# A change to a kernel

A Trainium2 kernel in raw Bass. Each change is traced through the code before it is run; then its result is given, and at the end why.

## The inputs

From the reference program:

~~~python
kernel_name = 'mk_dlrm_tower_d1_rec_r8_109c0c'
~~~

The reference program's inputs, by name, type and shape:

~~~text
dense_ctx: float32 [512, 16]
ids: int32 [512, 32]
tbl_0: float32 [125000, 64]
tbl_1: float32 [1250, 64]
tbl_2: float32 [1250, 64]
tbl_3: float32 [1000, 64]
tbl_4: float32 [1250, 64]
tbl_5: float32 [1000, 64]
tbl_6: float32 [125000, 64]
tbl_7: float32 [1000, 64]
tbl_8: float32 [125000, 64]
tbl_9: float32 [1000, 64]
tbl_10: float32 [1000, 64]
tbl_11: float32 [1000, 64]
tbl_12: float32 [1250, 64]
tbl_13: float32 [1250, 64]
tbl_14: float32 [1250, 64]
tbl_15: float32 [1250, 64]
tbl_16: float32 [12500, 64]
tbl_17: float32 [12500, 64]
tbl_18: float32 [1000, 64]
tbl_19: float32 [1000, 64]
tbl_20: float32 [1250, 64]
tbl_21: float32 [1250, 64]
tbl_22: float32 [12500, 64]
tbl_23: float32 [12500, 64]
tbl_24: float32 [1250, 64]
tbl_25: float32 [12500, 64]
tbl_26: float32 [1250, 64]
tbl_27: float32 [1000, 64]
tbl_28: float32 [1250, 64]
tbl_29: float32 [1000, 64]
tbl_30: float32 [1000, 64]
tbl_31: float32 [1000, 64]
W_top1: float32 [208, 512]
b_top1: float32 [512]
W_top2: float32 [512, 256]
b_top2: float32 [256]
W_top3: float32 [256, 1]
L0_rec_W1: float32 [128, 1024]
L0_rec_b1: float32 [128]
L0_rec_W2: float32 [128, 2048]
L0_rec_b2: float32 [128]
~~~

## The kernel

This version passes the check below.

~~~python
from collections import namedtuple
from contextlib import ExitStack
import concourse.bass as bass
from concourse import mybir
ALU = mybir.AluOpType
ACT = mybir.ActivationFunctionType
F32 = mybir.dt.float32
F32R = mybir.dt.float32r
I32 = mybir.dt.int32
P = 128
BANK = 512
B, F, D = 512, 32, 64
NC = 2
N = NC * BANK
UB = N // D
U = B // UB
Q = P // F
NG = UB // Q
T1 = 4
A_ARR, B_ARR = 4, 4
HG, MG = 64 // A_ARR, F // B_ARR
T2 = A_ARR * B_ARR
L1T = 1 + T1
PER = L1T + T2
FAR = "far"
FORM1 = ((0, 1), (FAR,), (2, 3))
MULT1 = (0, 1, 2, FAR, 3)
STEPS = len(FORM1) + T2 // 2
RING = 8
SPLIT = ((4, 5), (7,), (10, 11), (12, 13))
RESTS = (4, 5, 6, 7)
XF = F // 2
XC = P // (NC * XF)
XK = 3 * XF
GRING = 2
HI = 1 + len(SPLIT)
CTX = 16
N1, N2 = 512, 256
HEAD_PARTS = (slice(0, B - 2 * UB), slice(B - 2 * UB, B))
HEAD_LOADS = 6
def build(nc, ids, offs, table, w1a, w1b, w1x, minus, b1, w2, b2, wt1z1, wt1z2, bt1, wt2, bt2, wt3, ctxT, out):
    rows = nc.dram_tensor("rows", (U, 2 * F, N), F32, kind="Internal").ap()
    def fields(offset, dims):
        return bass.AP(rows.tensor, offset * N, [[2 * F * N, U]] + [[s * N, n] for s, n in dims] + [[1, N]])
    rep_src = fields(0, [(0, Q), (1, F)])
    roll_src = [fields(4 * t, [(1, Q), (1, F)]) for t in range(T1)]
    x_src = [[bass.AP(rows.tensor, side * XF * N + c * BANK, [[2 * F * N, U], [0, XC], [N, XF], [1, BANK]])
              for c in range(NC)] for side in range(2)]
    b_src = [fields(MG * j, [(0, HG), (1, MG)]) for j in range(B_ARR)]
    store_dst = [bass.AP(rows.tensor, copy * F * N, [[2 * F * N, U], [NG * D, Q], [N, F], [1, NG * D]]) for copy in range(2)]
    ctx = ExitStack()
    with ctx:
        def sb(name, shape, dt=F32):
            return ctx.enter_context(nc.sbuf_tensor(name, shape, dt))
        def pb(name, shape):
            return ctx.enter_context(nc.psum_tensor(name, shape, F32))
        def sem(name):
            return ctx.enter_context(nc.semaphore(name))
        ids_sb = sb("ids_sb", [P, U * NG], I32)
        offs_sb = sb("offs_sb", [P, 1], I32)
        idx = sb("idx", [P, U * NG], I32)
        idx_now = sb("idx_now", [P, 2, NG], I32)
        gathered = [sb(f"gathered{g}", [P, NG * D]) for g in range(2)]
        rep = sb("rep", [P, N])
        roll = sb("roll", [P, T1, N])
        x_sides = sb("x_sides", [P, 2, BANK])
        hb = sb("hb", [P, B_ARR, N])
        xa = [sb(f"xa{i}", [P, N]) for i in range(A_ARR)]
        x1 = sb("x1", [P, N])
        feat1 = sb("feat1", [P, T1, N])
        feat2 = sb("feat2", [P, RING, N])
        feat_x = sb("feat_x", [P, BANK])
        part_x = sb("part_x", [P, BANK], F32R)
        split_x = sb("split_x", [P, BANK], F32R)
        part = sb("part", [P, GRING, 2, N], F32R)
        rest = sb("rest", [P, GRING, 2, N], F32R)
        w1_sb = sb("w1_sb", [P, T1, P])
        w1b_sb = sb("w1b_sb", [P, T1, P])
        w1x_sb = sb("w1x_sb", [P, 2, P])
        w1x_sum = sb("w1x_sum", [P, P])
        w1x_part = sb("w1x_part", [P, P], F32R)
        w1x_split = sb("w1x_split", [P, P], F32R)
        minus_sb = sb("minus_sb", [P, 2])
        w2_sb = sb("w2_sb", [P, T2, P])
        w2_part = sb("w2_part", [P, T2, P], F32R)
        w2_rest = sb("w2_rest", [P, T2, P], F32R)
        b1_sb, b2_sb = sb("b1_sb", [P, 1]), sb("b2_sb", [P, 1])
        wt1z1_sb, wt1z2_sb = sb("wt1z1_sb", [P, N1]), sb("wt1z2_sb", [P, N1])
        bt1_sb = sb("bt1_sb", [P, N1 // P])
        wt2_sb = sb("wt2_sb", [P, N1 // P, N2])
        bt2_sb = sb("bt2_sb", [P, N2 // P])
        wt3_sb = sb("wt3_sb", [P, N2 // P])
        z1_now, z2_now = sb("z1_now", [P, UB]), sb("z2_now", [P, UB])
        z1, z2 = sb("z1", [P, B]), sb("z2", [P, B])
        t1 = sb("t1", [P, N1 // P, B])
        t2 = sb("t2", [P, N2 // P, B])
        y_sb = sb("y_sb", [1, B])
        x1_ps = pb("x1_ps", [P, N])
        top2_ps = x1_ps[:, 0:N2 // P * B].rearrange("p (n b) -> p n b", b=B)
        x2_ps = pb("x2_ps", [P, N])
        head_ps = pb("head_ps", [P, N1 // P, B])
        y_ps = x2_ps[0:1, 0:B]
        s_ids, s_idx, s_idx_now = sem("s_ids"), sem("s_idx"), sem("s_idx_now")
        s_gather, s_store = [[sem(f"{n}{g}") for g in range(2)] for n in ("s_gather", "s_store")]
        s_store_first = sem("s_store_first")
        s_w1, s_w2, s_bias, s_head = sem("s_w1"), sem("s_w2"), sem("s_bias"), sem("s_head")
        s_ctx = sem("s_ctx")
        s_rep, s_x_sides = sem("s_rep"), sem("s_x_sides")
        s_roll = [sem(f"s_roll{t}") for t in range(T1)]
        s_hb = [sem(f"s_hb{j}") for j in range(B_ARR)]
        s_xa = [sem(f"s_xa{i}") for i in range(A_ARR)]
        s_w1_ready, s_w2_part, s_w2_rest = sem("s_w1_ready"), sem("s_w2_part"), sem("s_w2_rest")
        s_feat = sem("s_feat")
        s_part = sem("s_part")
        s_rest = sem("s_rest")
        s_tile = sem("s_tile")
        s_x1, s_x2 = sem("s_x1"), sem("s_x2")
        s_z1, s_z2 = sem("s_z1"), sem("s_z2")
        s_top1, s_t1, s_top2, s_t2 = sem("s_top1"), sem("s_t1"), sem("s_top2"), sem("s_t2")
        s_y_ps, s_y, s_out = sem("s_y_ps"), sem("s_y"), sem("s_out")
        def stored(pair, g):
            return (pair + g) * 32
        At = namedtuple("At", "tile step split")
        start = At(0, 0, 0)
        def at1(turn):
            return At(turn * PER + L1T, turn * STEPS + len(FORM1), turn * HI + 1)
        def at2(turn):
            return At(turn * PER + 2 * L1T, turn * STEPS + 2 * len(FORM1), turn * HI + 2)
        end = at1(U - 1)
        block = ctx.enter_context(nc.Block())
        @block.gpsimd
        def _(pool):
            def gather(u, g):
                nc.gpsimd.tensor_copy(idx_now[:, g], idx[:, bass.ds(u * NG, NG)]).then_inc(s_idx_now, 1)
                pool.wait_ge(s_idx_now, u + 1)
                pool.nop(nofuse=True)
                for n in range(NG):
                    pool.indirect_dma_start(
                        gathered[g][:, n * D:(n + 1) * D], None, table,
                        bass.IndirectOffsetOnAxis(ap=idx_now[:, g, n:n + 1], axis=0)).then_inc(s_gather[g], 16)
            def store(pair, g):
                pool.wait_ge(s_gather[g], (pair + 1) * (16 * NG))
                pool.nop(nofuse=True)
                for dst in store_dst:
                    pool.dma_start(dst[pair * 2 + g], gathered[g][:]).then_inc(s_store[g], 16)
            pool.wait_ge(s_ids, 32)
            nc.gpsimd.tensor_tensor(idx[:], ids_sb[:], offs_sb[:].to_broadcast([P, U * NG]), ALU.add).then_inc(s_idx, 1)
            pool.wait_ge(s_idx, 1)
            gather(0, 0)
            gather(1, 1)
            store(0, 1)
            pool.wait_ge(s_store_first, 32)
            gather(2, 0)
            pool.wait_ge(s_store[1], 32)
            gather(3, 1)
            for g in range(2):
                store(1, g)
            with pool.Fori(2, U // 2) as pair:
                for g in range(2):
                    pool.wait_ge(s_store[g], stored(pair - 1, g))
                    gather(pair * 2 + g, g)
                for g in range(2):
                    store(pair, g)
        @block.sync
        def _(sp):
            def load_layer1(unit, pair, g, before=None):
                if before is None:
                    sp.wait_ge(s_store_first, 32)
                    sp.dma_start(rep[:], rep_src[unit]).then_inc(s_rep, 16)
                else:
                    sp.wait_ge(s_store[g], stored(pair, g))
                    sp.nop(nofuse=True)
                for n, tiles in enumerate(FORM1):
                    if before is not None:
                        sp.wait_ge(s_feat, before.step + n + 1)
                        sp.nop(nofuse=True)
                        if n == len(FORM1) - 1:
                            sp.dma_start(rep[:], rep_src[unit]).then_inc(s_rep, 16)
                    if tiles == (FAR,):
                        for side in range(2):
                            for c in range(NC):
                                half = slice(c * XC * XF, (c + 1) * XC * XF)
                                sp.dma_start(x_sides[half, side], x_src[side][c][unit]).then_inc(s_x_sides, 16)
                    else:
                        for t in tiles:
                            sp.dma_start(roll[:, t, :], roll_src[t][unit]).then_inc(s_roll[t], 16)
            def load_b(unit, j):
                sp.dma_start(hb[:, j, :], b_src[j][unit]).then_inc(s_hb[j], 16)
            def load_a(i):
                src = x1[i:i + (HG - 1) * MG + 1:MG]
                sp.dma_start(xa[i][:], src.unsqueeze(1).to_broadcast([HG, MG, N])).then_inc(s_xa[i], 16)
            def turn(t, pair=None, g=0):
                if pair is not None:
                    load_layer1(t + 2, pair, g, at1(t))
                step = at2(t).step
                sp.wait_ge(s_x1, t + 2)
                sp.nop(nofuse=True)
                for i in range(A_ARR - 1):
                    sp.wait_ge(s_feat, step + B_ARR // 2 * (i + 1))
                    load_a(i)
                for j in range(B_ARR):
                    if j % 2 == 0:
                        sp.wait_ge(s_feat, step + (T2 - B_ARR + j) // 2 + 1)
                        sp.nop(nofuse=True)
                    load_b(t + 1, j)
                load_a(A_ARR - 1)
            sp.dma_start(ids_sb[:], ids).then_inc(s_ids, 16)
            sp.dma_start(offs_sb[:], offs).then_inc(s_ids, 16)
            sp.dma_start(w1_sb[:], w1a).then_inc(s_w1, 16)
            sp.dma_start(w1b_sb[:], w1b).then_inc(s_w1, 16)
            sp.dma_start(w1x_sb[:], w1x).then_inc(s_w1, 16)
            sp.dma_start(minus_sb[:], minus).then_inc(s_w1, 16)
            sp.dma_start(b1_sb[:], b1).then_inc(s_bias, 16)
            sp.dma_start(b2_sb[:], b2).then_inc(s_bias, 16)
            sp.dma_start(w2_sb[:], w2).then_inc(s_w2, 16)
            sp.wait_ge(s_gather[0], 16 * NG)
            for dst in store_dst:
                sp.dma_start(dst[0], gathered[0][:]).then_inc(s_store_first, 16)
            load_layer1(0, 0, 0)
            load_layer1(1, 0, 1, start)
            for j in range(B_ARR - 1):
                load_b(0, j)
            sp.wait_ge(s_x1, 1)
            load_a(0)
            load_b(0, B_ARR - 1)
            for i in range(1, A_ARR):
                load_a(i)
            for dst, src in ((wt1z1_sb, wt1z1), (wt1z2_sb, wt1z2), (bt1_sb, bt1),
                             (wt2_sb, wt2), (bt2_sb, bt2), (wt3_sb, wt3)):
                sp.dma_start(dst[:], src).then_inc(s_head, 16)
            with sp.Fori(0, U // 2 - 1) as pair:
                for g in range(2):
                    turn(pair * 2 + g, pair + 1, g)
            turn(U - 2)
            sp.wait_ge(s_y, 1)
            sp.dma_start(out.rearrange("b o -> o b"), y_sb[:]).then_inc(s_out, 16)
            sp.wait_ge(s_out, 16)
        @block.vector
        def _(dve):
            def form_rest(dst, value, rounded, group):
                dve.wait_ge(s_part, group + 1)
                nc.vector.tensor_tensor(dst, value, rounded.bitcast(F32), ALU.subtract).then_inc(s_rest, 1)
            def split_rows(dst, value, rounded, column):
                return nc.vector.scalar_tensor_tensor(dst, rounded.bitcast(F32), minus_sb[:, column:column + 1],
                                                      value, ALU.mult, ALU.add)
            def layer1(unit, at, before=None):
                dve.wait_ge(s_rep, (unit + 1) * 16)
                for n, tiles in enumerate(FORM1):
                    if tiles == (FAR,):
                        dve.wait_ge(s_x_sides, (unit + 1) * (16 * 2 * NC))
                        out, a, b = feat_x[:], x_sides[:, 0], x_sides[:, 1]
                    else:
                        for t in tiles:
                            dve.wait_ge(s_roll[t], (unit + 1) * 16)
                        pair = slice(tiles[0], tiles[0] + 2)
                        out, a, b = feat1[:, pair, :], rep[:].unsqueeze(1).to_broadcast([P, 2, N]), roll[:, pair, :]
                    if before is not None and tiles == (FAR,):
                        dve.wait_ge(s_rest, before.split + 1)
                    elif before is not None:
                        dve.wait_ge(s_tile, before.tile + MULT1.index(tiles[-1]) + 1)
                    nc.vector.tensor_tensor(out, a, b, ALU.mult).then_inc(s_feat, 1)
                dve.wait_ge(s_feat, at.step + FORM1.index((FAR,)) + 1)
                dve.wait_ge(s_part, at.split + 1)
                if before is not None:
                    dve.wait_ge(s_tile, before.tile + MULT1.index(FAR) + 1)
                split_rows(split_x[:], feat_x[:], part_x[:], 1).then_inc(s_rest, 1)
            def layer2(unit, at, before=None):
                def rest_of(k):
                    q, n = SPLIT[k][0], len(SPLIT[k])
                    form_rest(rest[:, k % GRING, 0:n, :], feat2[:, q % RING:q % RING + n, :],
                              part[:, k % GRING, 0:n, :], at.split + k)
                for q in range(0, T2, 2):
                    i, j = divmod(q, B_ARR)
                    if j == 0:
                        dve.wait_ge(s_xa[i], (unit + 1) * 16)
                    if i == 0:
                        dve.wait_ge(s_hb[j], (unit + 1) * 16)
                        dve.wait_ge(s_hb[j + 1], (unit + 1) * 16)
                    if q >= RING:
                        dve.wait_ge(s_tile, at.tile + q + 1 - RING + 1)
                    elif before is not None:
                        dve.wait_ge(s_tile, before.tile + T2 + q + 1 - RING + 1)
                    slot = q % RING
                    nc.vector.tensor_tensor(feat2[:, slot:slot + 2, :], xa[i][:].unsqueeze(1).to_broadcast([P, 2, N]),
                                            hb[:, j:j + 2, :], ALU.mult).then_inc(s_feat, 1)
                    for k, after in enumerate(RESTS):
                        if after == q // 2:
                            rest_of(k)
            dve.wait_ge(s_w1, 64)
            nc.vector.tensor_tensor(w1_sb[:], w1_sb[:], w1b_sb[:], ALU.add).then_inc(s_w1_ready, 1)
            nc.vector.tensor_tensor(w1x_sum[:], w1x_sb[:, 0], w1x_sb[:, 1], ALU.add).then_inc(s_w1_ready, 1)
            dve.wait_ge(s_w1_ready, 2)
            nc.vector.tensor_copy(w1x_part[:], w1x_sum[:]).then_inc(s_w1_ready, 1)
            dve.wait_ge(s_w1_ready, 3)
            split_rows(w1x_split[:], w1x_sum[:], w1x_part[:], 0).then_inc(s_w1_ready, 1)
            dve.wait_ge(s_w2, 16)
            nc.vector.tensor_copy(w2_part[:], w2_sb[:]).then_inc(s_w2_part, 1)
            dve.wait_ge(s_w2_part, 1)
            nc.vector.tensor_tensor(w2_rest[:], w2_sb[:], w2_part[:].bitcast(F32), ALU.subtract).then_inc(s_w2_rest, 1)
            layer1(0, start)
            layer1(1, at1(0), start)
            layer2(0, at2(0))
            with dve.Fori(1, U - 1) as t:
                layer1(t + 1, at1(t), at1(t - 1))
                layer2(t, at2(t), at2(t - 1))
            layer2(U - 1, end, at2(U - 2))
            dve.wait_ge(s_y_ps, len(HEAD_PARTS))
            nc.vector.tensor_copy(y_sb[:], y_ps).then_inc(s_y, 1)
        @block.scalar
        def _(act):
            def round_x(at, before=None):
                act.wait_ge(s_feat, at.step + FORM1.index((FAR,)) + 1)
                if before is not None:
                    act.wait_ge(s_rest, before.split + 1)
                nc.scalar.activation(part_x[:], feat_x[:], ACT.Copy).then_inc(s_part, 1)
            def round_part(k, at, before=None):
                q, n = SPLIT[k][0], len(SPLIT[k])
                act.wait_ge(s_feat, at.step + q // 2 + 1)
                if k >= GRING:
                    act.wait_ge(s_tile, at.tile + SPLIT[k - GRING][-1] + 1)
                elif before is not None:
                    act.wait_ge(s_tile, before.tile + SPLIT[k - GRING][-1] + 1)
                nc.scalar.activation(part[:, k % GRING, 0:n, :], feat2[:, q % RING:q % RING + n, :],
                                     ACT.Copy).then_inc(s_part, 1)
            def relu_sums(samples, src, bias, dst, sums, done):
                for b in samples:
                    last = nc.scalar.activation(dst[:, b * D:(b + 1) * D], src[:, b * D:(b + 1) * D], ACT.Relu,
                                                bias=bias[:], accum_out=sums[:, b:b + 1])
                if UB - 1 in samples:
                    last.then_inc(done, 1)
            def keep(sums, kept, unit, read, done):
                act.wait_ge(read, unit + 1)
                nc.scalar.activation(kept[:, bass.ds(unit * UB, UB)], sums[:], ACT.Copy).then_inc(done, 1)
            def drain1(samples, unit, at, first=False):
                if 0 in samples:
                    act.wait_ge(s_tile, at.tile + L1T)
                    if not first:
                        act.wait_ge(s_z1, unit)
                        for i in range(A_ARR):
                            act.wait_ge(s_xa[i], unit * 16)
                relu_sums(samples, x2_ps if first else x1_ps, b1_sb, x1, z1_now, s_x1)
            def drain2(unit, at, first=False):
                act.wait_ge(s_tile, at.tile + T2)
                if not first:
                    act.wait_ge(s_z2, unit)
                relu_sums(range(UB), x2_ps, b2_sb, x2_ps, z2_now, s_x2)
                keep(z2_now, z2, unit, s_x2, s_z2)
            def turn(t, before1, before2=None):
                round_x(at1(t), before1)
                if before2 is not None:
                    drain2(t - 1, before2)
                drain1(range(8), t + 1, at1(t))
                round_part(0, at2(t), before2)
                drain1(range(8, UB), t + 1, at1(t))
                for k in range(1, len(SPLIT)):
                    round_part(k, at2(t), before2)
                keep(z1_now, z1, t + 1, s_x1, s_z1)
            def relu_top1(h):
                cols = HEAD_PARTS[h]
                for n in range(N1 // P):
                    act.wait_ge(s_top1, h * (N1 // P) + n + 1)
                    nc.scalar.activation(t1[:, n, cols], head_ps[:, n, cols], ACT.Relu,
                                         bias=bt1_sb[:, n:n + 1]).then_inc(s_t1, 1)
            def relu_top2(h):
                cols = HEAD_PARTS[h]
                for n in range(N2 // P):
                    act.wait_ge(s_top2, h * (N2 // P) + n + 1)
                    nc.scalar.activation(t2[:, n, cols], top2_ps[:, n, cols], ACT.Relu,
                                         bias=bt2_sb[:, n:n + 1]).then_inc(s_t2, 1)
            act.wait_ge(s_bias, 32)
            round_x(start)
            drain1(range(UB), 0, start, first=True)
            keep(z1_now, z1, 0, s_x1, s_z1)
            turn(0, start)
            with act.Fori(1, U - 1) as t:
                turn(t, at1(t - 1), at2(t - 1))
            act.wait_ge(s_z1, U)
            act.dma_start(z1[0:(CTX - 1) * MG + 1:MG], ctxT).then_inc(s_ctx, 16)
            drain2(U - 2, at2(U - 2))
            for k in range(len(SPLIT)):
                round_part(k, end, at2(U - 2))
            relu_top1(0)
            drain2(U - 1, end)
            relu_top2(0)
            relu_top1(1)
            relu_top2(1)
        @block.tensor
        def _(pe):
            def chunks(ps, w, x, start, stop):
                for c in range(NC):
                    last = nc.tensor.matmul(ps[:, c * BANK:(c + 1) * BANK], w, x[:, c * BANK:(c + 1) * BANK],
                                            start=start, stop=stop)
                return last
            def chunks_x(ps, start, stop):
                for c in range(NC):
                    held = slice(c * XC * XF, c * XC * XF + XK)
                    last = nc.tensor.matmul(ps[:, c * BANK:(c + 1) * BANK], w1x_split[held], split_x[held],
                                            start=start, stop=stop)
                return last
            def layer1(unit, at, ps):
                for n, t in enumerate(MULT1):
                    start, stop = n == 0, n == L1T - 1
                    if t == FAR:
                        pe.wait_ge(s_rest, at.split + 1)
                        chunks_x(ps, start, stop).then_inc(s_tile, 1)
                    else:
                        step, = [k for k, tiles in enumerate(FORM1) if t in tiles]
                        pe.wait_ge(s_feat, at.step + step + 1)
                        chunks(ps, w1_sb[:, t, :], feat1[:, t, :], start, stop).then_inc(s_tile, 1)
            def layer2(unit, at, first=False):
                if not first:
                    pe.wait_ge(s_x2, unit)
                whole = [q for q in range(T2) if not any(q in group for group in SPLIT)]
                for q in range(T2):
                    for k, group in enumerate(SPLIT):
                        if q != group[0]:
                            continue
                        pe.wait_ge(s_part, at.split + k + 1)
                        for n, g in enumerate(group):
                            chunks(x2_ps, w2_part[:, g, :], part[:, k % GRING, n, :], g == 0, False)
                            chunks(x2_ps, w2_rest[:, g, :], part[:, k % GRING, n, :], False, False)
                        pe.wait_ge(s_rest, at.split + k + 1)
                        for n, g in enumerate(group):
                            chunks(x2_ps, w2_part[:, g, :], rest[:, k % GRING, n, :],
                                   False, g == T2 - 1).then_inc(s_tile, 1)
                    if q in whole:
                        pe.wait_ge(s_feat, at.step + q // 2 + 1)
                        chunks(x2_ps, w2_sb[:, q, :], feat2[:, q % RING, :], q == 0, q == T2 - 1).then_inc(s_tile, 1)
            pe.wait_ge(s_w1_ready, 4)
            layer1(0, start, x2_ps)
            layer1(1, at1(0), x1_ps)
            pe.wait_ge(s_w2_rest, 1)
            pe.wait_ge(s_x1, 1)
            layer2(0, at2(0), first=True)
            with pe.Fori(1, U - 1) as t:
                pe.wait_ge(s_x1, t + 1)
                layer1(t + 1, at1(t), x1_ps)
                layer2(t, at2(t))
            def top1(h, units):
                cols = HEAD_PARTS[h]
                pe.wait_ge(s_z2, units)
                for n in range(N1 // P):
                    w = slice(n * P, (n + 1) * P)
                    nc.tensor.matmul(head_ps[:, n, cols], wt1z1_sb[:, w], z1[:, cols], start=True, stop=False)
                    nc.tensor.matmul(head_ps[:, n, cols], wt1z2_sb[:, w], z2[:, cols],
                                     start=False, stop=True).then_inc(s_top1, 1)
            def top2(h):
                cols = HEAD_PARTS[h]
                for n in range(N2 // P):
                    for k in range(N1 // P):
                        if n == 0:
                            pe.wait_ge(s_t1, h * (N1 // P) + k + 1)
                        last = nc.tensor.matmul(top2_ps[:, n, cols], wt2_sb[:, k, n * P:(n + 1) * P],
                                                t1[:, k, cols], start=k == 0, stop=k == N1 // P - 1)
                    last.then_inc(s_top2, 1)
            def top3(h):
                cols = HEAD_PARTS[h]
                for k in range(N2 // P):
                    pe.wait_ge(s_t2, h * (N2 // P) + k + 1)
                    last = nc.tensor.matmul(y_ps[:, cols], wt3_sb[:, k:k + 1], t2[:, k, cols],
                                            start=k == 0, stop=k == N2 // P - 1)
                last.then_inc(s_y_ps, 1)
            pe.wait_ge(s_head, 16 * HEAD_LOADS)
            pe.wait_ge(s_ctx, 16)
            top1(0, U - 2)
            layer2(U - 1, end)
            top2(0)
            top1(1, U)
            top3(0)
            top2(1)
            top3(1)
def kernel(**inputs):
    import numpy as np
    import concourse.bacc as bacc
    from concourse.bass_utils import run_bass_kernel_spmd
    x = {k: np.ascontiguousarray(v) for k, v in inputs.items()}
    tables = [x[f"tbl_{f}"] for f in range(F)]
    starts = np.cumsum([0] + [t.shape[0] for t in tables[:-1]]).astype(np.int32)
    f = np.arange(F)
    order = np.array([(r % MG % 4) * HG + r // MG + (64 if r % MG >= 4 else 0) for r in range(P)])
    w1 = x["L0_rec_W1"].reshape(P, F, F)[order]
    shift = np.arange(Q * T1).reshape(T1, Q)
    to = (f[None, None, :] + shift[:, :, None]) % F
    frm = np.broadcast_to(f, to.shape)
    w1a = w1[:, frm, to].transpose(2, 3, 1, 0).reshape(P, T1, P)
    w1b = w1[:, to, frm].transpose(2, 3, 1, 0).reshape(P, T1, P).copy()
    w1b[:F, 0] = 0.0
    low, high = f[:XF], f[XF:]
    w1x = np.stack([w1[:, low, high].T, w1[:, high, low].T], axis=1)
    copy = np.arange(P) // XF % XC
    w2 = x["L0_rec_W2"].reshape(P, A_ARR, HG, B_ARR, MG).transpose(2, 4, 1, 3, 0).reshape(P, T2, P)
    top1 = x["W_top1"]
    direct = order >= 64
    wt1z1 = np.zeros((P, N1), top1.dtype)
    wt1z1[direct] = top1[order[direct] - 64]
    wt1z1[0:(CTX - 1) * MG + 1:MG] = top1[64 + P:]
    arrays = {
        "ids": x["ids"].reshape(U, Q, NG, F).transpose(1, 3, 0, 2).reshape(P, U * NG),
        "offs": np.tile(starts, Q).reshape(P, 1),
        "table": np.concatenate(tables, axis=0),
        "w1a": w1a, "w1b": w1b, "w1x": np.tile(w1x, (NC * XC, 1, 1)),
        "minus": np.where(copy[:, None] == np.array([1, 2]), -1.0, 0.0).astype(np.float32),
        "b1": x["L0_rec_b1"][order].reshape(P, 1),
        "w2": w2, "b2": x["L0_rec_b2"].reshape(P, 1),
        "wt1z1": wt1z1, "wt1z2": top1[64:64 + P],
        "bt1": x["b_top1"].reshape(N1 // P, P).T,
        "wt2": x["W_top2"].reshape(N1 // P, P, N2).transpose(1, 0, 2),
        "bt2": x["b_top2"].reshape(N2 // P, P).T,
        "wt3": x["W_top3"].reshape(N2 // P, P).T,
        "ctxT": x["dense_ctx"].T,
    }
    nc = bacc.Bacc("TRN2", target_bir_lowering=False, num_devices=1)
    feed, aps = {}, []
    for name, a in arrays.items():
        a = np.ascontiguousarray(a)
        feed["in_" + name] = a
        aps.append(nc.dram_tensor("in_" + name, a.shape, mybir.dt.from_np(a.dtype), kind="ExternalInput").ap())
    aps.append(nc.dram_tensor("out_y", (B, 1), F32, kind="ExternalOutput").ap())
    build(nc, *aps)
    return run_bass_kernel_spmd(nc, [feed], core_ids=[0]).results[0]["out_y"]
~~~

## The check

Each version is built for the chip and then run in the instruction-level simulator with its race detector on. The run must end, and the outputs must be finite and agree with the reference within bounds. A version can fail by a data race, a semaphore race, a deadlock, NaN or inf, wrong values, a read of memory that it has not written, or a refusal by the build. The simulator fills memory that was never written with NaN and refuses most reads of bytes that still belong to an earlier tile.

## Change 1, to the kernel above

~~~diff
--- before.py
+++ after.py
@@ -26,6 +26,7 @@
 FORM1 = ((0, 1), (FAR,), (2, 3))
 MULT1 = (0, 1, 2, FAR, 3)
 STEPS = len(FORM1) + T2 // 2
+FIRST = tuple(t for tiles in FORM1 for t in tiles)
 RING = 8
 SPLIT = ((4, 5), (7,), (10, 11), (12, 13))
 RESTS = (4, 5, 6, 7)
@@ -110,6 +111,7 @@
         s_hb = [sem(f"s_hb{j}") for j in range(B_ARR)]
         s_xa = [sem(f"s_xa{i}") for i in range(A_ARR)]
         s_w1_ready, s_w2_part, s_w2_rest = sem("s_w1_ready"), sem("s_w2_part"), sem("s_w2_rest")
+        s_first = sem("s_first")
         s_feat = sem("s_feat")
         s_part = sem("s_part")
         s_rest = sem("s_rest")
@@ -123,9 +125,9 @@
         At = namedtuple("At", "tile step split")
         start = At(0, 0, 0)
         def at1(turn):
-            return At(turn * PER + L1T, turn * STEPS + len(FORM1), turn * HI + 1)
+            return At(turn * PER + L1T, turn * STEPS, turn * HI + 1)
         def at2(turn):
-            return At(turn * PER + 2 * L1T, turn * STEPS + 2 * len(FORM1), turn * HI + 2)
+            return At(turn * PER + 2 * L1T, turn * STEPS + len(FORM1), turn * HI + 2)
         end = at1(U - 1)
         block = ctx.enter_context(nc.Block())
         @block.gpsimd
@@ -172,8 +174,11 @@
                     sp.nop(nofuse=True)
                 for n, tiles in enumerate(FORM1):
                     if before is not None:
-                        sp.wait_ge(s_feat, before.step + n + 1)
-                        sp.nop(nofuse=True)
+                        if before is start:
+                            sp.wait_ge(s_first, FIRST.index(tiles[-1]) + 1)
+                        else:
+                            sp.wait_ge(s_feat, before.step + n + 1)
+                            sp.nop(nofuse=True)
                         if n == len(FORM1) - 1:
                             sp.dma_start(rep[:], rep_src[unit]).then_inc(s_rep, 16)
                     if tiles == (FAR,):
@@ -243,27 +248,36 @@
             def split_rows(dst, value, rounded, column):
                 return nc.vector.scalar_tensor_tensor(dst, rounded.bitcast(F32), minus_sb[:, column:column + 1],
                                                       value, ALU.mult, ALU.add)
-            def layer1(unit, at, before=None):
+            def split_x_rows(at):
+                dve.wait_ge(s_part, at.split + 1)
+                split_rows(split_x[:], feat_x[:], part_x[:], 1).then_inc(s_rest, 1)
+            def first_layer1():
+                dve.wait_ge(s_rep, 16)
+                for t in FIRST:
+                    if t == FAR:
+                        dve.wait_ge(s_x_sides, 16 * 2 * NC)
+                        out, a, b = feat_x[:], x_sides[:, 0], x_sides[:, 1]
+                    else:
+                        dve.wait_ge(s_roll[t], 16)
+                        out, a, b = feat1[:, t, :], rep[:], roll[:, t, :]
+                    nc.vector.tensor_tensor(out, a, b, ALU.mult).then_inc(s_first, 1)
+                split_x_rows(start)
+            def layer1(unit, at, before):
                 dve.wait_ge(s_rep, (unit + 1) * 16)
-                for n, tiles in enumerate(FORM1):
+                for tiles in FORM1:
                     if tiles == (FAR,):
                         dve.wait_ge(s_x_sides, (unit + 1) * (16 * 2 * NC))
+                        dve.wait_ge(s_rest, before.split + 1)
                         out, a, b = feat_x[:], x_sides[:, 0], x_sides[:, 1]
                     else:
                         for t in tiles:
                             dve.wait_ge(s_roll[t], (unit + 1) * 16)
+                        dve.wait_ge(s_tile, before.tile + MULT1.index(tiles[-1]) + 1)
                         pair = slice(tiles[0], tiles[0] + 2)
                         out, a, b = feat1[:, pair, :], rep[:].unsqueeze(1).to_broadcast([P, 2, N]), roll[:, pair, :]
-                    if before is not None and tiles == (FAR,):
-                        dve.wait_ge(s_rest, before.split + 1)
-                    elif before is not None:
-                        dve.wait_ge(s_tile, before.tile + MULT1.index(tiles[-1]) + 1)
                     nc.vector.tensor_tensor(out, a, b, ALU.mult).then_inc(s_feat, 1)
-                dve.wait_ge(s_feat, at.step + FORM1.index((FAR,)) + 1)
-                dve.wait_ge(s_part, at.split + 1)
-                if before is not None:
-                    dve.wait_ge(s_tile, before.tile + MULT1.index(FAR) + 1)
-                split_rows(split_x[:], feat_x[:], part_x[:], 1).then_inc(s_rest, 1)
+                dve.wait_ge(s_tile, before.tile + MULT1.index(FAR) + 1)
+                split_x_rows(at)
             def layer2(unit, at, before=None):
                 def rest_of(k):
                     q, n = SPLIT[k][0], len(SPLIT[k])
@@ -297,7 +311,7 @@
             nc.vector.tensor_copy(w2_part[:], w2_sb[:]).then_inc(s_w2_part, 1)
             dve.wait_ge(s_w2_part, 1)
             nc.vector.tensor_tensor(w2_rest[:], w2_sb[:], w2_part[:].bitcast(F32), ALU.subtract).then_inc(s_w2_rest, 1)
-            layer1(0, start)
+            first_layer1()
             layer1(1, at1(0), start)
             layer2(0, at2(0))
             with dve.Fori(1, U - 1) as t:
@@ -309,8 +323,10 @@
         @block.scalar
         def _(act):
             def round_x(at, before=None):
-                act.wait_ge(s_feat, at.step + FORM1.index((FAR,)) + 1)
-                if before is not None:
+                if before is None:
+                    act.wait_ge(s_first, FIRST.index(FAR) + 1)
+                else:
+                    act.wait_ge(s_feat, at.step + FORM1.index((FAR,)) + 1)
                     act.wait_ge(s_rest, before.split + 1)
                 nc.scalar.activation(part_x[:], feat_x[:], ACT.Copy).then_inc(s_part, 1)
             def round_part(k, at, before=None):
@@ -404,8 +420,11 @@
                         pe.wait_ge(s_rest, at.split + 1)
                         chunks_x(ps, start, stop).then_inc(s_tile, 1)
                     else:
-                        step, = [k for k, tiles in enumerate(FORM1) if t in tiles]
-                        pe.wait_ge(s_feat, at.step + step + 1)
+                        if at is start:
+                            pe.wait_ge(s_first, FIRST.index(t) + 1)
+                        else:
+                            step, = [k for k, tiles in enumerate(FORM1) if t in tiles]
+                            pe.wait_ge(s_feat, at.step + step + 1)
                         chunks(ps, w1_sb[:, t, :], feat1[:, t, :], start, stop).then_inc(s_tile, 1)
             def layer2(unit, at, first=False):
                 if not first:
~~~

### Trace

1. The hunks, in order.
 - `FIRST` flattens `FORM1` to `(0, 1, FAR, 2, 3)`.
 - A new semaphore `s_first` appears.
 - `at1` and `at2` lose three from their `step` field, because unit 0's products no longer count on `s_feat`.
 - SP `load_layer1` waits on `s_first` when `before is start`. It guards `rep`, `roll` and `x_sides`, and the `nop` goes away on that branch.
 - DVE gains `split_x_rows` and `first_layer1`. `layer1` now takes `before` always, and the `s_feat` wait ahead of `split_rows` is gone. Buffers: `feat1`, `feat_x`, `split_x`.
 - The DVE call for unit 0 becomes `first_layer1()`.
 - ACT `round_x` waits on `s_first` when `before is None`. Buffers: `feat_x`, `part_x`.
 - PE `layer1` picks `s_first` when `at is start`, else `s_feat`. Buffers: `feat1`, and PSUM `x2_ps` and `x1_ps`.

2. Count bases. `STEPS` = 3 + 8 = 11 and `L1T` = 5. DVE now raises `s_feat` by 3 in `layer1(1)`, by 8 in `layer2(0)`, then by 11 per loop trip. `at1(0).step` = 0, `at2(0).step` = 3, `at1(1).step` = 11, `at2(1).step` = 14. The number of units is U = 512 // 16 = 32, so `end = at1(31)` has step 341. Before the last `layer2`, DVE has completed 11 for turn 0 and 11 for each of t = 1..30, which is 341. `end.step` agrees. The tile and split fields are unchanged, and so are the increments behind them. The arithmetic closes.

3. SP for unit 1: `load_layer1(1, 0, 1, start)`. In this function no local name hides the outer `start`, so `before is start` is true. The waits are `FIRST.index(1) + 1` = 2 for rolls 0 and 1, `FIRST.index(FAR) + 1` = 3 for `x_sides`, and `FIRST.index(3) + 1` = 5 for `rep` and rolls 2 and 3. DVE's `s_first` increments 1 and 2 follow its reads of `roll[0]` and `roll[1]`, 3 follows `x_sides`, and 5 follows the last read of `rep`. Is the missing `nop` a hazard? The wait still stands ahead of the DMA in the same SP stream, and the Trainium skill (DMA page) says semaphore waits happen on the issuing sequencer before dispatch. The overwrite is ordered by the wait itself.
 In turns, `at1(t)` builds a new tuple, so `is start` is false and the `s_feat` branch is taken: `at1(t).step + n + 1` is 1, 2, 3 for t = 0, which are unit 1's products, as required before unit 2 is loaded.

4. DVE `first_layer1`. It waits `s_rep >= 16`, then `s_roll[0] >= 16`, `s_roll[1]`, `s_x_sides >= 64`, `s_roll[2]` and `s_roll[3]`. All these loads are issued by `load_layer1(0, 0, 0)` with `before is None`, without waiting on compute. Unit 1's increments of the same semaphores come only after `s_first` reaches 2, 3 and 5, so no wait of 16 or 64 can be met by them. The operands `feat1[:, t, :]`, `rep[:]` and `roll[:, t, :]` are all [128, 1024] F32 in SBUF, and are legal.

5. The dropped `s_feat` wait before `split_rows`. Is `feat_x` read before its write lands? The Trainium skill (VectorE page) warns that same-engine read-after-write is not safe without a semaphore. `split_x_rows` waits `s_part >= at.split + 1`. That increment is from ACT's `part_x` copy, which itself waited for `s_first >= 3` in unit 0 (or `s_feat >= at.step + 2` later), after the `feat_x` write. The chain DVE write, ACT, `s_part`, DVE read closes it. `split_x`'s previous readers are covered by `dve.wait_ge(s_tile, before.tile + MULT1.index(FAR) + 1)`, which is kept.

6. ACT: `round_x(start)` has `before` None and waits `s_first >= 3`. DVE reaches that without help from PE. Then `s_part` = 1, and DVE's `split_x_rows(start)` makes `s_rest` = 1. `drain1(..., first=True)` next waits `s_tile >= 5`.

7. PE: `layer1(0, start, x2_ps)`. The outer `start` is passed as `at`. Does `at is start` hold inside? The loop body begins `start, stop = n == 0, n == L1T - 1`. That assignment makes `start` a local of PE's `layer1`, and it holds a bool: True for n = 0, False after. The new test `if at is start:` stands in the same function below it, so it compares an `At` tuple with a bool. It is false on every trip, unit 0 included. No exception is raised, since the local is assigned before it is read.

8. What is then emitted for unit 0. With n = 0, t = 0: `step` = 0 and `at.step` = 0, so PE gets `wait_ge(s_feat, 1)` ahead of its first matmuls. For t = 1 it is also 1, for t = 2 and t = 3 it is 3. No `s_first` wait is emitted on PE at all.

9. Who can raise `s_feat` to 1? `first_layer1` increments `s_first` and `s_rest`, not `s_feat`. The first `s_feat` increment is in DVE `layer1(1, at1(0), start)`, on the pair (0, 1). Ahead of it stands `dve.wait_ge(s_tile, before.tile + MULT1.index(tiles[-1]) + 1)` = 0 + 1 + 1 = 2. `s_tile` is incremented only by PE matmuls, the first of them those of `layer1(0)`. PE is blocked on `s_feat >= 1` with `s_tile` = 0. Each waits on the other.

10. Could another engine break the cycle? ACT is stopped at `s_tile >= 5`. SP goes on past `s_first` = 5, loads unit 1 and three `hb` tiles, then stops at `s_x1 >= 1`, which needs ACT. Pool increments neither `s_feat` nor `s_tile`. Nothing breaks it, on any schedule.

11. Is anything met earlier? Up to the stop, DVE has written `feat1`, `feat_x`, `split_x` and the weight splits, all ordered by steps 4 and 5. PE has issued no matmul, so no PSUM access has taken place. No race, NaN or refusal comes before the halt.

12. Weighing: the rebasing, the SP guards, the ACT wait and the DVE chain hold. The one fault is the shadowed name on PE, which leaves `s_feat >= 1` waiting for a product that itself waits for `s_tile >= 2`. It is certain and comes at the very first matmul. The forecast is a deadlock.

Verdict before the run: it deadlocks (chance of passing: 2 in 100).

### Result

The version deadlocked.

~~~text
DeadlockException: Deadlock detected!
simulate(): machine quiescent with 54 timeline(s) still parked — deadlock:
  core 0 I-1349: parked on SemWait { wait: SyncWait { sync_type: semaphore, id: 96, ant_name: Some("barrier_Pool_Activation_PE_DVE_SP_gather"), wait_mode: sem_ge_imm, wait_value: Some(4), wait_reg: None }, receive_overhead_ns: 8 }
  core 0 I-262: parked on SemWait { wait: SyncWait { sync_type: semaphore, id: 135, ant_name: Some("s_x1"), wait_mode: sem_ge_imm, wait_value: Some(1), wait_reg: None }, receive_overhead_ns: 0 }
  core 0 I-526: parked on SemWait { wait: SyncWait { sync_type: semaphore, id: 134, ant_name: Some("s_tile"), wait_mode: sem_ge_imm, wait_value: Some(2), wait_reg: None }, receive_overhead_ns: 7 }
  core 0 I-713: parked on SemWait { wait: SyncWait { sync_type: semaphore, id: 134, ant_name: Some("s_tile"), wait_mode: sem_ge_imm, wait_value: Some(5), wait_reg: None }, receive_overhead_ns: 8 }
[cut]
~~~

## Trying a fix

Steps 7 to 10 found it. `s_tile` 2 is DVE's wait in `layer1(1)`, `s_tile` 5 is ACT's `drain1` and `s_x1` 1 is SP's; PE's line is cut. Renaming PE's local flag lets `at is start` reach the outer tuple.

~~~diff
--- before.py
+++ after.py
@@ -416,8 +416,8 @@
             def layer1(unit, at, ps):
                 for n, t in enumerate(MULT1):
-                    start, stop = n == 0, n == L1T - 1
+                    opens, stop = n == 0, n == L1T - 1
                     if t == FAR:
                         pe.wait_ge(s_rest, at.split + 1)
-                        chunks_x(ps, start, stop).then_inc(s_tile, 1)
+                        chunks_x(ps, opens, stop).then_inc(s_tile, 1)
                     else:
                         if at is start:
@@ -426,5 +426,5 @@
                             step, = [k for k, tiles in enumerate(FORM1) if t in tiles]
                             pe.wait_ge(s_feat, at.step + step + 1)
-                        chunks(ps, w1_sb[:, t, :], feat1[:, t, :], start, stop).then_inc(s_tile, 1)
+                        chunks(ps, w1_sb[:, t, :], feat1[:, t, :], opens, stop).then_inc(s_tile, 1)
             def layer2(unit, at, first=False):
                 if not first:
~~~

PE's unit 0 now waits for `s_first` 1, 2, 4 and 5, and for `s_rest` 1, all raised by DVE without help from PE. `s_tile` then reaches 5 and frees DVE and ACT. Both calls still receive the accumulation flag. A hidden fault could lie in the rebased counts or the dropped `s_feat` wait, but 341 closes for `end`, and `s_part` orders the read of `feat_x`. A pass is likely. Chance of passing: 94 in 100.

The patched version passed the check.

The run confirms that PE's first matmuls now get their increments, and that the rebased counts, SP's guards and the dropped `s_feat` wait hold together in the simulator; none was tested alone, and the patched version was not run on a chip. The patch cures the fault and gives up no overlap and no part of the change. Renaming the outer `start` and testing the new name would also do.

## Why change 1 failed

The deciding rule is Python's scoping: a name assigned anywhere in a function is local throughout it unless it is declared `nonlocal` or `global`, so a nested function that assigns a name without such a declaration cannot also read the outer one by that name. Before the change the same shadowing was harmless, because PE's `layer1` never compared `at` with `start` and unit 0's products raised `s_feat`. A chip would hang too, because no instruction can supply the missing increment (not run).

The trace in hindsight. The forecast was right. Step 7 decided it, and step 9 closed the cycle. Step 4's "without waiting on compute" is loose: the loads wait for `s_store_first`, whose DMAs stand behind `s_gather[0]` and so behind Pool's index arithmetic, though not behind DVE, ACT or PE. Step 11 says that steps 4 and 5 order the weight splits too, but those steps do not treat them. The waits on `s_w1`, `s_w1_ready`, `s_w2` and `s_w2_part`, which the change left alone, order them.

To carry over. When a change adds a read of an outer name, such as an `is` test against a sentinel, check each nested function that reads it for a local of the same name. Then check which semaphore the branch really taken waits on, and who raises it first.
